# A change to a kernel

A Trainium2 kernel in raw Bass. Each change is traced through the code before it is run; then its result is given, and at the end why.

## The inputs

From the reference program:

~~~python
kernel_name = 'mk_decoder_preln_d2_seqx_r8_c7dfa6'
~~~

The reference program's inputs, by name, type and shape:

~~~text
x: float32 [32, 64, 128]
ctx_1024: float32 [32, 64, 128]
L0_attn_w_qkv: float32 [384, 128]
L0_attn_b_qkv: float32 [384]
L0_attn_ln_gamma: float32 [128]
L0_attn_ln_beta: float32 [128]
L0_xattn_w_q: float32 [128, 128]
L0_xattn_b_q: float32 [128]
L0_xattn_w_k: float32 [32, 128]
L0_xattn_b_k: float32 [32]
L0_xattn_w_v: float32 [32, 128]
L0_xattn_b_v: float32 [32]
L0_xattn_w_o: float32 [128, 128]
L0_xattn_b_o: float32 [128]
L0_ffn_gate_w: float32 [8, 128]
L0_ffn_lb_bias: float32 [8]
L0_ffn_expert_gate_w: float32 [8, 64, 128]
L0_ffn_expert_up_w: float32 [8, 64, 128]
L0_ffn_expert_down_w: float32 [8, 128, 64]
L0_ffn_shared_gate_w: float32 [128, 128]
L0_ffn_shared_up_w: float32 [128, 128]
L0_ffn_shared_down_w: float32 [128, 128]
L1_attn_Wkqv: float32 [16, 128, 264]
L1_attn_bkqv: float32 [16, 264]
L1_attn_Wp: float32 [128, 128]
L1_attn_bp: float32 [128]
L1_xattn_Wq: float32 [128, 128]
L1_xattn_bq: float32 [128]
L1_xattn_Wk: float32 [128, 128]
L1_xattn_bk: float32 [128]
L1_xattn_Wv: float32 [128, 128]
L1_xattn_bv: float32 [128]
L1_xattn_Wo: float32 [128, 128]
L1_xattn_bo: float32 [128]
L1_xattn_w1: float32 [64, 3]
L1_xattn_b1: float32 [64]
L1_xattn_w2: float32 [64, 64]
L1_xattn_b2: float32 [64]
L1_xattn_w3: float32 [1, 64]
L1_xattn_b3: float32 [1]
L1_ffn_w1: float32 [512, 128]
L1_ffn_conv_w: float32 [512, 1, 3]
L1_ffn_conv_b: float32 [512]
L1_ffn_w2: float32 [128, 512]
~~~

## The kernel

This version passes the check below. Parts that the changes do not touch are left out, as marked.

~~~python
from collections import namedtuple
from contextlib import ExitStack
import numpy as np
import concourse.bass as bass
from concourse import mybir
F32 = mybir.dt.float32
BF16 = mybir.dt.bfloat16
I32 = mybir.dt.int32
ALU = mybir.AluOpType
ACT = mybir.ActivationFunctionType
AX = mybir.AxisListType
B, S, D = 32, 64, 128
H, DH = 16, 8
P = 128
TILES = B * S // P
PAIRS = TILES // 2
TOK = 2 * P
PB = TOK // S
G = 4
# ... lines 20 to 29 left out
PACKS = {
# ... lines 31 to 37 left out
    "E": [("E_wq", D), ("E_wk", D), ("E_wv", D), ("E_bq", 1), ("E_bk", 1), ("E_bv", D), ("E_wo", D), ("E_bo", D),
          ("E_w1", P), ("E_b1", 1), ("E_w2", P), ("E_b2", 1), ("E_w3", 64), ("E_b3", 1),
# ... lines 40 to 45 left out
    def __init__(self, sem, base=0):
        self.sem, self.base = sem, base
    def at(self, n):
        return self.base + (max(n, 0) if isinstance(n, int) else n)
def offsets():
    at, width = {}, {}
# ... lines 52 to 59 left out
def build(nc, x_in, ctx_in, packs_in, out):
    at, width = offsets()
    with ExitStack() as ctx:
        def sb(name, shape, dt=F32):
            return ctx.enter_context(nc.sbuf_tensor(name, shape, dt))
# ... lines 65 to 83 left out
        def w(name, rows=P):
            pack, o, n = at[name]
            return wt[pack][0:rows, o:o + n]
# ... lines 87 to 104 left out
        vbd = sb("vbd", [P, PB, H // 2, 2, VW])
# ... lines 106 to 124 left out
        ksum = sb("ksum", [P, PB])
        bk64 = sb("bk64", [P, 1])
        ksb = sb("ksb", [P, PB, H])
# ... lines 128 to 131 left out
        feats = sb("feats", [3, PB * H])
        hid1 = sb("hid1", [P, PB * H])
        hid2 = sb("hid2", [P, PB * H])
# ... lines 135 to 173 left out
        psT = [ctx.enter_context(nc.psum_tensor(f"psT{i}", [P, 512], F32)) for i in range(2)]
# ... lines 175 to 181 left out
        hiddenbank = [psS[0], psS[1], psQ, psT[0], psT[1]]
        maskbank = [psS[0], psS[1], psT[0], psT[1]]
        downbank = [psV, psQ]
        psTb = [t[:, :].bitcast(BF16) for t in psT]
# ... lines 186 to 245 left out
        def pe_queries(pe, a, j):
            s = a.s
            pe.wait_ge(s.xT.sem, s.xT.at(j + 1))
            if a.wide:
                pe.wait_ge(s.pT.sem, s.pT.at(G * (j - 1)))
                pe.wait_ge(s.row.sem, s.row.at(j))
                for t in range(2):
                    o = psT[0][:, t * H:(t + 1) * H]
# ... lines 254 to 266 left out
        def pe_value_projection(pe, a, j):
# ... lines 268 to 273 left out
            for b in range(PB):
# ... lines 275 to 278 left out
        def act_tokens(act, a, j):
# ... lines 280 to 282 left out
            if a.affine:
                nc.scalar.activation(xT[:], psK[:, 0:TOK], ACT.Identity, bias=w("beta"), scale=w("gamma")).then_inc(s.xT.sem, 1)
            else:
                nc.scalar.activation(xT[:], psK[:, 0:TOK], ACT.Copy).then_inc(s.xT.sem, 1)
        def act_queries(act, a, j, units=range(G)):
            s = a.s
            if isinstance(j, int) and j == 0:
                act.wait_ge(kb[a.st].sem, kb[a.st].at(2))
            act.wait_ge(s.k_ps.sem, s.k_ps.at(j + 1))
            for g in units:
                act.wait_ge(s.scores.sem, s.scores.at(G * j + g - 3))
                nc.scalar.activation(qx[:, g, :], psK[:, 0:TOK], ACT.Identity, bias=querybias[:, g:g + 1],
                                     scale=w("groupmask")[:, g:g + 1]).then_inc(s.q.sem, 1)
        def act_plain_queries(act, a, j):
            act.wait_ge(e.mean_ps.sem, e.mean_ps.at(j))
            nc.scalar.activation(qT[:], psK[:, 0:TOK], ACT.Identity, bias=w(a.w + "_bq")).then_inc(e.q.sem, 1)
        def act_keys(act, a, j):
# ... lines 300 to 302 left out
            for h in range(HG):
                nc.scalar.activation(kx[:, h, :], psK[:, TOK:2 * TOK], ACT.Identity, bias=keybias[:, h:h + 1],
                                     scale=w("headmask")[:, h:h + 1]).then_inc(s.k.sem, 1)
        def dve_values(dve, a, j):
# ... lines 307 to 309 left out
            v = psV[:, 0:PB * 64].rearrange("p (b q d) -> p b q d", b=PB, d=DH)
            bias = w(a.w + "_bv").rearrange("p (e q d) -> p e q d", e=2, d=DH)
            for e in range(2):
                r = slice(64 * e, 64 * e + 64)
                nc.vector.tensor_tensor(vbd[r, :, :, e, 0:DH], v[r, :, :, :], bc(bias[r, e, :, :], 1, PB),
                                        ALU.add).then_inc(s.v.sem, 1)
        def pe_scores(pe, a, j, units):
# ... lines 317 to 320 left out
            for g in units:
                for b in range(PB):
# ... lines 323 to 325 left out
                    if b == PB - 1:
                        last.then_inc(s.scores.sem, 1)
        def dve_rowmax(dve, a, j, g):
            s = a.s
            if a is E1 and g == 0:
                dve.wait_ge(e.kept.sem, e.kept.at(j))
            dve.wait_ge(s.scores.sem, s.scores.at(G * j + g + 1))
            nc.vector.tensor_reduce(rowmax[:, g, :, :].rearrange("p t h -> p (t h)"),
                                    scorebank[g % 3][:, :].rearrange("p (r m) -> p r m", m=S), AX.X, ALU.max).then_inc(s.rowmax.sem, 1)
        def dve_shift(dve, a, j, g):
            s = a.s
            dve.wait_ge(s.rowmax.sem, s.rowmax.at(G * j + g + 1))
            dve.wait_ge(s.exp.sem, s.exp.at(G * j + g - 3))
            if a is E1:
                dve.wait_ge(e_stored[g].sem, e_stored[g].at(16 * j))
            nc.vector.tensor_tensor(shifted[:, g, :].rearrange("p (r m) -> p r m", m=S),
                                    scorebank[g % 3][:, :].rearrange("p (r m) -> p r m", m=S),
                                    bc(rowmax[:, g, :, :].rearrange("p t h -> p (t h)"), 2, S), ALU.subtract).then_inc(s.shift.sem, 1)
        def act_exp(act, a, j, g):
            s = a.s
            act.wait_ge(s.shift.sem, s.shift.at(G * j + g + 1))
            if a is E2:
                nc.scalar.activation(tempered[:, g, :], tempered[:, g, :], ACT.Exp, scale=a.scale).then_inc(s.exp.sem, 1)
                return
            if a is E1:
                act.wait_ge(e.z.sem, e.z.at(G * j + g - 3))
                act.wait_ge(e.sq.sem, e.sq.at(G * j + g - 3))
            else:
                act.wait_ge(s.tr.sem, s.tr.at(G * j + g - 3))
            nc.scalar.activation(probs[:, g, :], shifted[:, g, :], ACT.Exp, scale=a.scale).then_inc(s.exp.sem, 1)
        def pe_transpose(pe, a, j, g):
            s = a.s
            pe.wait_ge(s.exp.sem, s.exp.at(G * j + g + 1))
            for k in range(4):
                last = nc.tensor.transpose(psT[a.tbank(g)][:, k * P:(k + 1) * P], a.p[:, g, k * P:(k + 1) * P], ident)
            last.then_inc(s.tr.sem, 1)
        def act_probsT(act, a, j, g):
            s = a.s
            act.wait_ge(s.tr.sem, s.tr.at(G * j + g + 1))
            nc.scalar.activation(probsT[:, g % 2, :, :].rearrange("p k n -> p (k n)"), psT[a.tbank(g)][:, :],
                                 ACT.Copy).then_inc(s.pT.sem, 1)
# ... lines 367 to 430 left out
        slots = [psK[:, 0:TOK], psQ[:, 0:TOK], psT[1][:, 0:TOK]]
# ... lines 432 to 461 left out
        def pe_wide_scores(pe, a, j, g):
            s = a.s
            for h in range(HG * g, HG * g + HG):
# ... lines 465 to 469 left out
                for b in range(PB):
# ... lines 471 to 474 left out
        def act_wide_queries(act, a, j, heads_):
            s = a.s
            for h in heads_:
                act.wait_ge(s.q_ps.sem, s.q_ps.at(H * j + h + 1))
                act.wait_ge(s.scores.sem, s.scores.at(H * j + h - 2))
                nc.scalar.activation(qh[:, h % 3, :], slots[h % 3], ACT.Identity, bias=colq[:, h:h + 1]).then_inc(s.q.sem, 1)
        def act_rowterm(act, a, j):
# ... lines 482 to 484 left out
            nc.scalar.activation(rowterm[:].rearrange("p t h -> p (t h)"), psT[0][:, 0:2 * H], ACT.Copy).then_inc(s.row.sem, 1)
# ... lines 486 to 505 left out
        def dve_keysum(dve, a, j):
            s = a.s
            dve.wait_ge(s.k.sem, s.k.at(HG * j + HG))
            dve.wait_ge(e.q.sem, e.q.at(j + 1))
            nc.vector.tensor_reduce(ksum[:], psK[:, TOK:2 * TOK].rearrange("p (b m) -> p b m", m=S), AX.X, ALU.add).then_inc(e.ksum.sem, 1)
            dve.wait_ge(e.ksum.sem, e.ksum.at(j + 1))
            dve.wait_ge(e.mean_ps.sem, e.mean_ps.at(j))
            nc.vector.scalar_tensor_tensor(out=ksb[:], in0=bc(ksum[:], 2, H), scalar=bk64[:], in1=bc(w("E_headblk"), 1, PB),
                                           op0=ALU.add, op1=ALU.mult).then_inc(e.ksb.sem, 1)
        def pe_means(pe, a, j):
            pe.wait_ge(e.ksb.sem, e.ksb.at(j + 1))
            pe.wait_ge(e.q.sem, e.q.at(j + 1))
            pe.wait_ge(E2.s.v.sem, E2.s.v.at(2 * (j - 1)))
            for b in range(PB):
# ... lines 520 to 525 left out
            dve.wait_ge(e.feat_ps.sem, e.feat_ps.at(j))
            nc.vector.tensor_scalar(feat[:, 0, :, :], psV[:, 0:2 * H].rearrange("p (t h) -> p t h", h=H),
                                    1.0 / S, None, ALU.mult).then_inc(e.mean.sem, 1)
        def act_squares(act, a, j, g):
            s = a.s
            act.wait_ge(s.exp.sem, s.exp.at(G * j + g + 1))
            act.wait_ge(e.z2.sem, e.z2.at(G * j + g - 3))
            nc.scalar.activation(squares[:, g, :], probs[:, g, :], ACT.Square).then_inc(e.sq.sem, 1)
        def dve_sums(dve, a, j, g):
            s = a.s
            h4 = slice(HG * g, HG * g + HG)
            if g == 0:
                dve.wait_ge(e.var.sem, e.var.at(j))
            dve.wait_ge(s.exp.sem, s.exp.at(G * j + g + 1))
            nc.vector.tensor_reduce(esums[:, 0, :, h4], probs[:, g, :].rearrange("p (t h m) -> p t h m", t=2, m=S), AX.X,
                                    ALU.add).then_inc(e.z.sem, 1)
            dve.wait_ge(e.sq.sem, e.sq.at(G * j + g + 1))
            nc.vector.tensor_reduce(esums[:, 1, :, h4], squares[:, g, :].rearrange("p (t h m) -> p t h m", t=2, m=S), AX.X,
                                    ALU.add).then_inc(e.z2.sem, 1)
        def dve_keep(dve, a, j):
            dve.wait_ge(a.s.rowmax.sem, a.s.rowmax.at(G * j + G))
            dve.wait_ge(e.feat_ps.sem, e.feat_ps.at(j))
            nc.vector.tensor_scalar(feat[:, 1, :, :].rearrange("p t (g h) -> p t g h", h=HG),
                                    rowmax[:].rearrange("p g t h -> p t g h"), 1.0, None, ALU.mult).then_inc(e.kept.sem, 1)
        def dve_kept_softmax(dve, a, j, g):
            s = a.s
            dve.wait_ge(e_stored[g].sem, e_stored[g].at(16 * j + 16))
            dve.wait_ge(e.over_t.sem, e.over_t.at(j + 1))
            dve.wait_ge(s.tr.sem, s.tr.at(G * j + g - 3))
            nc.vector.tensor_tensor(tempered[:, g, :].rearrange("p (t h m) -> p t h m", t=2, m=S),
                                    kept[:, bass.ds(2 * j, 2), g * 256:(g + 1) * 256].rearrange("p t (h m) -> p t h m", m=S),
                                    bc(half_over_t[:, :, HG * g:HG * g + HG], 3, S), ALU.mult).then_inc(s.shift.sem, 1)
        def dve_variance(dve, j, step):
            z, z2 = esums[:, 0, :, :], esums[:, 1, :, :]
            if step == 0:
                dve.wait_ge(e.z.sem, e.z.at(G * j + G))
                nc.vector.reciprocal(recipz[:], z).then_inc(e.v.sem, 1)
            elif step < 3:
                dve.wait_ge(e.z2.sem, e.z2.at(G * j + G))
                dve.wait_ge(e.v.sem, e.v.at(3 * j + step))
                nc.vector.tensor_tensor(z2, z2, recipz[:], ALU.mult).then_inc(e.v.sem, 1)
            else:
                dve.wait_ge(e.v.sem, e.v.at(3 * j + 3))
                dve.wait_ge(e.feat_ps.sem, e.feat_ps.at(j))
                nc.vector.tensor_scalar(feat[:, 2, :, :], z2, 1.0 / S, 1.0 / (S - 1), ALU.subtract, ALU.mult).then_inc(e.var.sem, 1)
        def dve_features(dve, j):
            dve.wait_ge(e.feat_ps.sem, e.feat_ps.at(j + 1))
            dve.wait_ge(e.h_ps.sem, e.h_ps.at(2 * j))
            nc.vector.tensor_copy(feats[:], psT[1][0:3, 0:PB * H]).then_inc(e.feats.sem, 1)
        def dve_log_t(dve, j):
            dve.wait_ge(e.logt_ps.sem, e.logt_ps.at(j + 1))
            dve.wait_ge(e.inv_t.sem, e.inv_t.at(j))
            nc.vector.tensor_scalar(logt[:], psT[1][:, 0:2 * H].rearrange("p (t h) -> p t h", h=H), w("E_b3"),
                                    float(np.log(0.1)), ALU.add, ALU.max).then_inc(e.logt.sem, 1)
            dve.wait_ge(e.logt.sem, e.logt.at(j + 1))
            nc.vector.tensor_scalar(logt[:], logt[:], float(np.log(10.0)), None, ALU.min).then_inc(e.clipped.sem, 1)
        def dve_over_t(dve, j):
            dve.wait_ge(e.inv_t.sem, e.inv_t.at(j + 1))
            dve.wait_ge(E2.s.shift.sem, E2.s.shift.at(G * j))
            nc.vector.tensor_scalar(half_over_t[:], over_t[:], 0.5, None, ALU.mult).then_inc(e.over_t.sem, 1)
        def pe_features(pe, j):
            pe.wait_ge(e.var.sem, e.var.at(j + 1))
            pe.wait_ge(e.kept.sem, e.kept.at(j + 1))
            pe.wait_ge(e.mean.sem, e.mean.at(j + 1))
            pe.wait_ge(e.logt.sem, e.logt.at(j))
            for b in range(2):
                for f in range(3):
                    last = nc.tensor.matmul(psT[1][0:3, b * 2 * H:(b + 1) * 2 * H], w("E_featsel")[:, 9 * b + 3 * f:9 * b + 3 * f + 3],
                                            feat[:, f, :, :].rearrange("p t h -> p (t h)"), start=(f == 0), stop=(f == 2))
            last.then_inc(e.feat_ps.sem, 1)
        def pe_network(pe, j, layer):
            if layer == 0:
                pe.wait_ge(e.feats.sem, e.feats.at(j + 1))
                nc.tensor.matmul(psT[1][:, 0:PB * H], w("E_w1", 3), feats[:], start=True, stop=True).then_inc(e.h_ps.sem, 1)
            elif layer == 1:
                pe.wait_ge(e.h.sem, e.h.at(2 * j + 1))
                nc.tensor.matmul(psT[1][:, 0:PB * H], w("E_w2"), hid1[:], start=True, stop=True).then_inc(e.h_ps.sem, 1)
            else:
                pe.wait_ge(e.h.sem, e.h.at(2 * j + 2))
                for b in range(2):
# ... lines 606 to 614 stand in the diff
        def act_inverse_t(act, j):
            act.wait_ge(e.clipped.sem, e.clipped.at(j + 1))
            act.wait_ge(e.over_t.sem, e.over_t.at(j))
            nc.scalar.activation(over_t[:], logt[:], ACT.Exp, scale=-1.0).then_inc(e.inv_t.sem, 1)
        def pe_hidden_tokens(pe, j):
            pe.wait_ge(cn.normed.sem, cn.normed.at(2 * j + 2))
            pe.wait_ge(c.xT.sem, c.xT.at(j))
            for t in range(2):
                last = nc.tensor.transpose(psK[:, t * P:(t + 1) * P], xn[:, t, :], ident)
            last.then_inc(cn.xT_ps.sem, 1)
        def pe_router(pe, j, odd):
            pe.wait_ge(c.xT.sem, c.xT.at(j + 1))
            pe.wait_ge(c.logits.sem, c.logits.at(j))
            for t in range(2):
                last = nc.tensor.matmul(psO[:, t * E8:(t + 1) * E8], tokensT[odd][:, t * P:(t + 1) * P], w("C_gate"),
                                        start=True, stop=True)
            last.then_inc(c.logits_ps.sem, 1)
        def pe_hidden(pe, j, odd, chunks):
            for k in chunks:
                pe.wait_ge(c.hidden.sem, c.hidden.at(FC * j + k + 1 - FC))
                nc.tensor.matmul(hiddenbank[k][:, 0:TOK], w("C_wg")[:, k * P:(k + 1) * P], tokensT[odd][:], start=True, stop=True)
                nc.tensor.matmul(hiddenbank[k][:, TOK:2 * TOK], w("C_wu")[:, k * P:(k + 1) * P], tokensT[odd][:], start=True,
                                 stop=True).then_inc(c.gate_up.sem, 1)
        def act_hidden_tokens(act, j, odd):
            act.wait_ge(cn.xT_ps.sem, cn.xT_ps.at(j + 1))
            act.wait_ge(c.gate_up.sem, c.gate_up.at(FC * (j - 1)))
            nc.scalar.activation(tokensT[odd][:], psK[:, 0:TOK], ACT.Copy).then_inc(c.xT.sem, 1)
        def act_hidden(act, j, chunks):
            for k in chunks:
                act.wait_ge(c.gate_up.sem, c.gate_up.at(FC * j + k + 1))
                act.wait_ge(c.hidden.sem, c.hidden.at(FC * j + k + 1 - FC))
                nc.scalar.activation(silu[:, k, :], hiddenbank[k][:, 0:TOK], ACT.Silu).then_inc(c.silu.sem, 1)
        def dve_logits(dve, j):
            dve.wait_ge(c.logits_ps.sem, c.logits_ps.at(j + 1))
            nc.vector.tensor_tensor(logits[:, bass.ds(2 * j, 2), :], psO[:, 0:2 * E8].rearrange("p (t e) -> p t e", e=E8),
                                    bc(w("C_lb"), 1, 2), ALU.add).then_inc(c.logits.sem, 1)
        def dve_hidden(dve, j, chunks):
            for k in chunks:
                dve.wait_ge(c.silu.sem, c.silu.at(FC * j + k + 1))
                nc.vector.tensor_tensor(hidden[:, k, bass.ds(j * TOK, TOK)], silu[:, k, :], hiddenbank[k][:, TOK:2 * TOK],
                                        ALU.mult).then_inc(c.hidden.sem, 1)
        def route_dve(dve):
            seq = [0]
            def then(ins):
                seq[0] += 1
                ins.then_inc(c.route.sem, 1)
                dve.wait_ge(c.route.sem, c.route.at(seq[0]))
            def best(key, one):
                then(nc.vector.tensor_reduce(tok1[:], key, AX.X, ALU.max))
                then(nc.vector.tensor_tensor(eq[:], key, bc(tok1[:], 2, E8), ALU.is_equal))
                then(nc.vector.tensor_tensor(eq[:], eq[:], bc(w("C_first"), 1, TILES), ALU.mult))
                then(nc.vector.tensor_reduce(tok1[:], eq[:], AX.X, ALU.max))
                then(nc.vector.tensor_tensor(one, eq[:], bc(tok1[:], 2, E8), ALU.is_equal))
            dve.wait_ge(c.logits.sem, c.logits.at(PAIRS))
            then(nc.vector.tensor_scalar(key[:], logits[:], 17.0, None, ALU.min))
            best(key[:], hot1[:])
            then(nc.vector.scalar_tensor_tensor(out=key[:], in0=hot1[:], scalar=-1e30, in1=key[:], op0=ALU.mult, op1=ALU.add))
            best(key[:], hot2[:])
            dve.wait_ge(c.sig.sem, c.sig.at(1))
            then(nc.vector.tensor_tensor(eq[:], hot1[:], hot2[:], ALU.add))
            nc.vector.tensor_tensor(sel[:], hot1[:], hot2[:], ALU.add).then_inc(c.sel.sem, 1)
            then(nc.vector.tensor_tensor(key[:], eq[:], score[:], ALU.mult))
            then(nc.vector.tensor_reduce(tok1[:], key[:], AX.X, ALU.add))
            then(nc.vector.tensor_scalar(tok1[:], tok1[:], 1e-8, None, ALU.add))
            then(nc.vector.reciprocal(tok1[:], tok1[:]))
            then(nc.vector.tensor_tensor(key[:], key[:], bc(tok1[:], 2, E8), ALU.mult))
            then(nc.vector.tensor_reduce(tally[:, 0:E8], eq[:].rearrange("p t e -> p e t"), AX.X, ALU.add))
            then(nc.vector.tensor_reduce(tally[:, E8:2 * E8], key[:].rearrange("p t e -> p e t"), AX.X, ALU.add))
            nc.vector.memset(carrier[:], 0.0).then_inc(c.tally.sem, 1)
            dve.wait_ge(c.total_ps.sem, c.total_ps.at(1))
            then(nc.vector.tensor_scalar(total[:, 0:E8], psO[:, 0:E8], 1.0, None, ALU.max))
            then(nc.vector.reciprocal(total[:, 0:E8], total[:, 0:E8]))
            then(nc.vector.tensor_tensor(total[:, E8:2 * E8], total[:, 0:E8], psO[:, E8:2 * E8], ALU.mult))
            means = total[:, E8:2 * E8].rearrange("p (k e) -> p e k", e=2)
            wd = w("C_wd").rearrange("p (k d) -> p k d", k=FC)
            for half in range(2):
                r = slice(64 * half, 64 * half + 64)
                then(nc.vector.tensor_tensor(wd[r, 0:4, :], wd[r, 0:4, :], bc(means[r, half, :], 2, D), ALU.mult))
            nc.vector.memset(carrier[:], 0.0).then_inc(c.wd.sem, 1)
        def route_pe(pe):
# ... lines 695 to 782 left out
        def act_shifts(act, j):
            act.wait_ge(fn.xT_ps.sem, fn.xT_ps.at(j + 1))
            act.wait_ge(f.h_ps.sem, f.h_ps.at(2 * j))
# ... lines 786 to 790 left out
        def pe_conv(pe, j, t):
# ... lines 792 to 795 left out
            last.then_inc(f.h_ps.sem, 1)
        def dve_bias(dve, j, t):
            dve.wait_ge(f.h_ps.sem, f.h_ps.at(2 * j + t + 1))
# ... lines 799 to 874 left out
        def tempered_sync(sp):
            def step(i):
                if within(i, 0, PAIRS - 1):
                    sp.wait_ge(E1.s.k_ps.sem, E1.s.k_ps.at(i + 1))
                    sp.dma_start(cT[:], ctx_in[:, bass.ds((i + 1) * TOK, TOK)]).then_inc(E1.s.ctx.sem, 16)
                if within(i, 0, PAIRS):
                    sp.wait_ge(E2.s.v_ps.sem, E2.s.v_ps.at(i))
                    sp.dma_start(vT[:], ctx_in[:, bass.ds(i * TOK, TOK)]).then_inc(E2.s.vctx.sem, 16)
# ... lines 883 to 895 left out
        def over_bodies(eng, step, ahead=2):
# ... lines 897 to 899 left out
            for i in range(PAIRS - ahead, PAIRS):
                step(i, tokens=False, scores=i < PAIRS - 1)
        def attention_pe(pe, a):
            def step(i, before=True, tokens=True, scores=True):
                before = before and a.out_proj
                queries, tokens = scores and a.queries, tokens and a.queries
# ... lines 906 to 909 left out
                pe_transpose(pe, a, i, 0)
# ... lines 911 to 914 left out
                pe_transpose(pe, a, i, 1)
# ... lines 916 to 919 left out
                if tokens:
# ... lines 921 to 924 left out
                if tokens:
                    pe_queries(pe, a, i + 2)
                pe_transpose(pe, a, i, 2)
                pe_values(pe, a, i, 1)
                pe_transpose(pe, a, i, 3)
                pe_values(pe, a, i, 2)
                pe_values(pe, a, i, 3)
            def wide_step(i, before=True, tokens=True, scores=True):
# ... lines 933 to 936 left out
                for g in range(G):
                    pe_transpose(pe, a, i, g)
# ... lines 939 to 946 left out
                    if tokens and g == 3:
                        pe_tokens_transposed(pe, a, i + 2)
                    pe_values(pe, a, i, g)
                if tokens:
# ... lines 951 to 968 left out
        def attention_act(act, a):
            def front(i):
                if a.queries:
# ... lines 972 to 974 left out
                    else:
                        act_queries(act, a, i)
                        act_keys(act, a, i)
            def step(i, before=True, tokens=True, scores=True):
                tokens = tokens and a.queries
                if before and a.out_proj:
                    act_headsT(act, a, i - 1)
                act_probsT(act, a, i, 0)
                act_probsT(act, a, i, 1)
                if tokens:
                    act_tokens(act, a, i + 2)
                if scores:
                    act_exp(act, a, i + 1, 0)
                if tokens:
                    act_queries(act, a, i + 2, (0, 1))
                act_probsT(act, a, i, 2)
                act_probsT(act, a, i, 3)
                if tokens:
                    act_keys(act, a, i + 2)
                    act_queries(act, a, i + 2, (2, 3))
                if scores:
                    act_exp(act, a, i + 1, 1)
                    act_exp(act, a, i + 1, 2)
                    act_exp(act, a, i + 1, 3)
            def wide_step(i, before=True, tokens=True, scores=True):
                for g in range(G):
                    if scores:
                        act_wide_queries(act, a, i + 1, range(HG * g, HG * g + 2))
                    act_probsT(act, a, i, g)
                    if before and g == 1:
                        act_headsT(act, a, i - 1)
                    if scores:
                        act_wide_queries(act, a, i + 1, range(HG * g + 2, HG * g + 3))
                        if g:
                            act_exp(act, a, i + 1, g - 1)
                        act_wide_queries(act, a, i + 1, range(HG * g + 3, HG * g + HG))
                if tokens:
                    front(i + 2)
                if scores:
                    act_exp(act, a, i + 1, 3)
# ... lines 1015 to 1019 left out
            for g in range(G):
                if g == 3:
                    front(1)
                act_exp(act, a, 0, g)
# ... lines 1024 to 1029 left out
        def attention_dve(dve, a):
            def softmax(i, after_first, after_second, residual):
# ... lines 1032 to 1038 left out
                elif a.queries:
                    dve_rowmax(dve, a, i, 0)
                    dve_rowmax(dve, a, i, 1)
                    residual()
                    dve_shift(dve, a, i, 0)
                    after_first()
                    dve_rowmax(dve, a, i, 2)
                    dve_shift(dve, a, i, 1)
                    dve_rowmax(dve, a, i, 3)
                    dve_shift(dve, a, i, 2)
                    after_second()
                    dve_shift(dve, a, i, 3)
                else:
                    dve_kept_softmax(dve, a, i, 0)
                    after_first()
                    dve_kept_softmax(dve, a, i, 1)
                    dve_kept_softmax(dve, a, i, 2)
                    dve_kept_softmax(dve, a, i, 3)
            def step(i, before=True, tokens=True, scores=True):
                tokens = tokens and a.queries
                def residual(j):
                    if before and a.out_proj:
                        dve_residual(dve, a, j)
                def after_first():
                    if tokens and a.affine:
                        dve_norm_plain(dve, a, i + 3)
                    elif tokens and a.wide:
                        dve_norm_apply(dve, a, i + 2)
                    if not a.queries:
                        residual(i - 1)
                def after_second():
                    if tokens and not a.wide:
                        dve_norm_apply(dve, a, i + 3)
                    if a.wide:
                        residual(i - 1)
                if tokens:
                    dve_norm_stats(dve, a, i + (2 if a.wide else 3))
                if scores:
                    softmax(i + 1, after_first, after_second, lambda: residual(i - 1))
                if before and not scores:
                    residual(i - 1)
                dve_reciprocal(dve, a, i)
                if scores:
                    dve_values(dve, a, i + 1)
                dve_heads(dve, a, i)
                if not a.out_proj:
                    dve_residual(dve, a, i)
            if a.wide:
                maps_dve(dve)
            if a.st in kb:
                bias_copies(dve, a)
            if a.queries:
                dve_norm(dve, a, 0)
                dve_norm(dve, a, 1)
            softmax(0, lambda: None, lambda: None, lambda: None)
            dve_values(dve, a, 0)
            if a.queries and not a.wide:
                dve_norm(dve, a, 2)
            over_bodies(dve, step, 2 if a.wide else 3)
            if a.out_proj:
                dve_residual(dve, a, PAIRS - 1)
            dve.wait_ge(a.s.res.sem, a.s.res.at(PAIRS))
        def attention_pool(pool, a):
            def step(j):
                pool_norm(pool, a, j)
            def wide_step(j):
                pool_cmask(pool, a, j)
                pool_norm(pool, a, j + 2)
            if not a.queries:
                return
            if a.wide:
                pool.wait_ge(loads["D"].sem, loads["D"].at(16))
                pool_norm(pool, a, 0)
                pool_norm(pool, a, 1)
                over_pairs(pool, wide_step, PAIRS - 2)
                pool_cmask(pool, a, PAIRS - 2)
                pool_cmask(pool, a, PAIRS - 1)
            else:
                over_pairs(pool, step, PAIRS)
        def within(i, lo, hi):
            return lo <= i < hi if isinstance(i, int) else True
        def over_tempered(eng, step, last=PAIRS - 2):
            for i in range(3):
                step(i)
            with eng.Fori(3, last) as i:
                step(i)
            for i in range(last, PAIRS + 3):
                step(i)
        def tempered_pe(pe):
            def step(i):
                first, mlp, second, output = within(i, 0, PAIRS), within(i, 1, PAIRS + 1), within(i, 2, PAIRS + 2), within(i, 3, PAIRS + 3)
                tokens = within(i, 0, PAIRS - 1)
                if first:
# ... lines 1132 to 1157 stand in the diff
                    pe_values(pe, E2, i - 2, 0)
                    pe_transpose(pe, E2, i - 2, 1)
                if mlp:
                    pe_network(pe, i - 1, 0)
# ... lines 1162 to 1175 stand in the diff
        def tempered_act(act):
            def step(i):
                first, mlp, second, output = within(i, 0, PAIRS), within(i, 1, PAIRS + 1), within(i, 2, PAIRS + 2), within(i, 3, PAIRS + 3)
                tokens = within(i, 0, PAIRS - 1)
                def unit(g):
# ... lines 1181 to 1219 stand in the diff
            act_keys(act, E1, 0)
            over_tempered(act, step)
        def tempered_dve(dve):
            def step(i):
                first, mlp, second, output = within(i, 0, PAIRS), within(i, 1, PAIRS + 1), within(i, 2, PAIRS + 2), within(i, 3, PAIRS + 3)
                norm = within(i, 0, PAIRS - 2)
                def temper(g):
                    if second:
                        dve_kept_softmax(dve, E2, i - 2, g)
# ... lines 1229 to 1274 stand in the diff
                    dve_reciprocal(dve, E2, i - 2)
                if mlp:
# ... lines 1277 to 1286 stand in the diff
            dve_keysum(dve, E1, 0)
            over_tempered(dve, step)
            dve.wait_ge(E2.s.res.sem, E2.s.res.at(PAIRS))
        def over_twos(eng, step):
            step(0, 0)
            step(1, 1)
            with eng.Fori(1, PAIRS // 2 - 1) as i:
                step(2 * i, 0)
                step(2 * i + 1, 1)
            step(PAIRS - 2, 0)
            step(PAIRS - 1, 1, more=False)
        def experts_pe(pe):
            def hidden_step(j, odd, more=True):
                pe_router(pe, j, odd)
                pe_hidden(pe, j, odd, (0, 1))
                if more:
                    pe_hidden_tokens(pe, j + 1)
                pe_hidden(pe, j, odd, (2, 3, 4))
            def down_step(j, odd, more=True):
                if more:
                    pe_choices(pe, j + 1)
                pe_down(pe, j, odd, 0)
                if more:
                    pe_masks(pe, j + 1)
                pe_down(pe, j, odd, 1)
            pe_hidden_tokens(pe, 0)
            over_twos(pe, hidden_step)
            route_pe(pe)
            pe_choices(pe, 0)
            pe_masks(pe, 0)
            over_twos(pe, down_step)
        def experts_act(act):
            def hidden_step(j, odd, more=True):
                act_hidden(act, j, (0, 1))
                if more:
                    act_hidden_tokens(act, j + 1, 1 - odd)
                act_hidden(act, j, (2, 3, 4))
            def choices_copy(j):
                act.wait_ge(c.sel_ps.sem, c.sel_ps.at(j + 1))
                act.wait_ge(c.mask_ps.sem, c.mask_ps.at(4 * j))
                nc.scalar.activation(selT[:], psK[0:E8, 0:TOK], ACT.Copy).then_inc(c.selT.sem, 1)
            act_hidden_tokens(act, 0, 0)
            over_twos(act, hidden_step)
            act.wait_ge(c.logits.sem, c.logits.at(PAIRS))
            nc.scalar.activation(score[:], logits[:], ACT.Sigmoid).then_inc(c.sig.sem, 1)
            over_pairs(act, choices_copy, PAIRS)
        def experts_dve(dve):
            def hidden_step(j, norm=True):
                dve_logits(dve, j)
                dve_hidden(dve, j, (0, 1, 2))
                if norm:
                    dve_stage_norm(dve, cn, j + 2)
                dve_hidden(dve, j, (3, 4))
            def down_step(j, odd, more=True):
                if more:
                    dve_masked(dve, j + 1, 1 - odd)
                    if not isinstance(j, int) or j + 2 < PAIRS:
                        dve_pick(dve, j + 2)
                dve_down_residual(dve, j, odd)
            dve_stage_norm(dve, cn, 0)
            dve_stage_norm(dve, cn, 1)
            over_pairs(dve, hidden_step, PAIRS - 2)
            hidden_step(PAIRS - 2, norm=False)
            hidden_step(PAIRS - 1, norm=False)
            nc.vector.tensor_copy(selmat[:], w("C_sel", E8)).then_inc(c.selmat.sem, 1)
            dve.wait_ge(c.selmat.sem, c.selmat.at(1))
            route_dve(dve)
            dve.wait_ge(c.sel.sem, c.sel.at(1))
            dve_pick(dve, 0)
            dve_masked(dve, 0, 0)
            dve_pick(dve, 1)
            over_twos(dve, down_step)
            dve.wait_ge(c.res.sem, c.res.at(PAIRS))
        def dve_stage_norm(dve, n, j):
            norm_stats(dve, n, j, tile_of(x, j), n.rstd, j)
            norm_apply(dve, n, j, tile_of(x, j), xn, n.xT_ps, j)
        def stage_norm_pool(pool, n):
            over_pairs(pool, lambda j: norm_rstd(pool, n, j, n.normed, 2 * j), PAIRS)
        def convolved_pe(pe):
            weights_pe(pe)
# ... lines 1367 to 1429 left out
        E1 = attention("E1", wst="E", cross=True, values=False, out_proj=False)
        E2 = attention("E2", wst="E", cross=True, queries=False, scale=1.0, guard=True)
        e = sems("E", "q bk64 ksum ksb mean_ps mean sq z z2 kept var feat_ps feats h_ps h logt_ps logt clipped inv_t over_t v "
# ... lines 1433 to 1436 left out
        mapbank = [psS[0], psS[1], psT[0], psT[1]]
        e_stored = [e.stored0, e.stored1, e.stored2, e.stored3]
        f, fn = sems("F", "wstep wsum wsum_ps weights edges amax astep ainv xi clip xq xs h_ps biased silu hmax hstep hinv outstep "
# ... lines 1440 to 1525 left out
def layouts(i):
# ... lines 1527 to 1583 left out
    c.update({
# ... lines 1585 to 1587 left out
        "E_w1": square(i["L1_xattn_w1"].T), "E_b1": col(i["L1_xattn_b1"]), "E_w2": square(i["L1_xattn_w2"].T),
# ... lines 1589 to 1613 left out
~~~

## The check

Each version is built for the chip and then run in the instruction-level simulator with its race detector on. The run must end, and the outputs must be finite and agree with the reference within bounds. A version can fail by a data race, a semaphore race, a deadlock, NaN or inf, wrong values, a read of memory that it has not written, or a refusal by the build. The simulator fills memory that was never written with NaN and refuses most reads of bytes that still belong to an earlier tile.

## Change 1, to the kernel above

~~~diff
--- before.py
+++ after.py
@@ -606,9 +606,11 @@
                     last = nc.tensor.matmul(psT[1][64 * b:64 * b + 64, 0:2 * H], w("E_w3"), hid2[:, b * 2 * H:(b + 1) * 2 * H],
                                             start=True, stop=True)
                 last.then_inc(e.logt_ps.sem, 1)
-        def act_network(act, j):
-            act.wait_ge(e.h_ps.sem, e.h_ps.at(2 * j + 1))
-            nc.scalar.activation(hid1[:], psT[1][:, 0:PB * H], ACT.Gelu, bias=w("E_b1")).then_inc(e.h.sem, 1)
+        def act_network(act, j, layer):
+            if layer == 0:
+                act.wait_ge(e.h_ps.sem, e.h_ps.at(2 * j + 1))
+                nc.scalar.activation(hid1[:], psT[1][:, 0:PB * H], ACT.Gelu, bias=w("E_b1")).then_inc(e.h.sem, 1)
+                return
             act.wait_ge(e.h_ps.sem, e.h_ps.at(2 * j + 2))
             act.wait_ge(e.logt_ps.sem, e.logt_ps.at(j))
             nc.scalar.activation(hid2[:], psT[1][:, 0:PB * H], ACT.Gelu, bias=w("E_b2")).then_inc(e.h.sem, 1)
@@ -1132,26 +1134,29 @@
                     pe_scores(pe, E1, i, (0,))
                 if tokens:
                     pe_tokens_transposed(pe, E1, i + 1)
+                if second:
+                    pe_network(pe, i - 2, 1)
                 if output:
                     pe_headsT(pe, E2, i - 3, more=within(i, 3, PAIRS + 2))
                 if first:
                     pe_scores(pe, E1, i, (1,))
+                if second:
+                    pe_network(pe, i - 2, 2)
                 if tokens:
                     pe_queries(pe, E1, i + 1)
                 if first:
                     pe_scores(pe, E1, i, (2,))
-                if mlp:
-                    pe_features(pe, i - 1)
                 if output:
                     pe_out(pe, E2, i - 3)
                 if first:
                     pe_means(pe, E1, i)
-                if second:
-                    pe_transpose(pe, E2, i - 2, 0)
                 if mlp:
+                    pe_features(pe, i - 1)
                     if first:
                         pe.wait_ge(e.mean.sem, e.mean.at(i + 1))
                     pe_value_projection(pe, E2, i - 1)
+                if second:
+                    pe_transpose(pe, E2, i - 2, 0)
                 if first:
                     pe_scores(pe, E1, i, (3,))
                 if second:
@@ -1162,14 +1167,8 @@
                 if second:
                     pe_values(pe, E2, i - 2, 1)
                     pe_transpose(pe, E2, i - 2, 2)
-                if mlp:
-                    pe_network(pe, i - 1, 1)
-                if second:
                     pe_values(pe, E2, i - 2, 2)
                     pe_transpose(pe, E2, i - 2, 3)
-                if mlp:
-                    pe_network(pe, i - 1, 2)
-                if second:
                     pe_values(pe, E2, i - 2, 3)
             pe_front(pe, E1, 0)
             over_tempered(pe, step)
@@ -1181,39 +1180,42 @@
                     if first:
                         act_exp(act, E1, i, g)
                         act_squares(act, E1, i, g)
-                if second:
-                    act_exp(act, E2, i - 2, 0)
-                    act_exp(act, E2, i - 2, 1)
                 if tokens:
                     act_tokens(act, E1, i + 1)
+                    act_queries(act, E1, i + 1, (0,))
+                if second:
+                    act_network(act, i - 2, 1)
                 if output:
                     act_headsT(act, E2, i - 3)
                 if tokens:
-                    act_queries(act, E1, i + 1, (0, 1))
+                    act_queries(act, E1, i + 1, (1,))
                 if second:
-                    act_probsT(act, E2, i - 2, 0)
+                    act_inverse_t(act, i - 2)
                 unit(0)
+                if second:
+                    act_exp(act, E2, i - 2, 0)
                 if tokens:
                     act_queries(act, E1, i + 1, (2,))
+                if second:
+                    act_exp(act, E2, i - 2, 1)
+                    act_probsT(act, E2, i - 2, 0)
+                if tokens:
                     act_keys(act, E1, i + 1)
                     act_queries(act, E1, i + 1, (3,))
                     act_plain_queries(act, E1, i + 1)
                 if second:
-                    act_exp(act, E2, i - 2, 2)
                     act_probsT(act, E2, i - 2, 1)
                 unit(1)
                 if second:
-                    act_exp(act, E2, i - 2, 3)
-                if mlp:
-                    act_network(act, i - 1)
-                if second:
+                    act_exp(act, E2, i - 2, 2)
                     act_probsT(act, E2, i - 2, 2)
                 unit(2)
                 if second:
+                    act_exp(act, E2, i - 2, 3)
                     act_probsT(act, E2, i - 2, 3)
                 unit(3)
                 if mlp:
-                    act_inverse_t(act, i - 1)
+                    act_network(act, i - 1, 0)
             act_tokens(act, E1, 0)
             act_queries(act, E1, 0)
             act_plain_queries(act, E1, 0)
@@ -1229,46 +1231,50 @@
                 def variance(k):
                     if mlp:
                         dve_variance(dve, i - 1, k)
-                temper(0)
                 variance(0)
-                temper(1)
+                if first:
+                    dve_rowmax(dve, E1, i, 0)
                 variance(1)
                 if first:
-                    dve_rowmax(dve, E1, i, 0)
+                    dve_rowmax(dve, E1, i, 1)
                 variance(2)
                 if first:
-                    dve_rowmax(dve, E1, i, 1)
+                    dve_shift(dve, E1, i, 0)
                 variance(3)
-                if first:
-                    dve_shift(dve, E1, i, 0)
+                if second:
+                    dve_log_t(dve, i - 2)
                 if first:
                     dve_means(dve, E1, i)
                 if output:
                     dve_residual(dve, E2, i - 3)
-                temper(2)
                 if first:
                     dve_rowmax(dve, E1, i, 2)
+                if second:
+                    dve_over_t(dve, i - 2)
+                if first:
                     dve_shift(dve, E1, i, 1)
-                temper(3)
+                temper(0)
+                temper(1)
+                if mlp:
+                    dve_features(dve, i - 1)
                 if first:
                     dve_sums(dve, E1, i, 0)
                     dve_rowmax(dve, E1, i, 3)
                     dve_shift(dve, E1, i, 2)
-                if mlp:
-                    dve_features(dve, i - 1)
+                temper(2)
                 if first:
                     dve_shift(dve, E1, i, 3)
+                temper(3)
                 if norm:
                     dve_norm_stats(dve, E1, i + 2)
                 if first:
                     dve_sums(dve, E1, i, 1)
                 if norm:
                     dve_norm_apply(dve, E1, i + 2)
+                if within(i, 0, PAIRS - 1):
+                    dve_keysum(dve, E1, i + 1)
                 if first:
                     dve_sums(dve, E1, i, 2)
-                if mlp:
-                    dve_log_t(dve, i - 1)
-                if first:
                     dve_sums(dve, E1, i, 3)
                     dve_keep(dve, E1, i)
                 if second:
@@ -1277,10 +1283,6 @@
                     dve_values(dve, E2, i - 1)
                 if second:
                     dve_heads(dve, E2, i - 2)
-                if mlp:
-                    dve_over_t(dve, i - 1)
-                if within(i, 0, PAIRS - 1):
-                    dve_keysum(dve, E1, i + 1)
             bias_copies(dve, E1)
             dve_norm(dve, E1, 0)
             dve_norm(dve, E1, 1)
~~~

### Trace

1. The hunks in order, without judgement.
- `act_network` is split by `layer`: 0 writes `hid1`, 1 writes `hid2`. It touches `psT[1]`, `e.h_ps`, `e.h` and `e.logt_ps`.
- `tempered_pe`: `pe_network(i - 2, 1)` and `pe_network(i - 2, 2)` move one step later, around scores unit 1. `pe_features(i - 1)` goes after `pe_means`, and the first E2 transpose goes after the value projection.
- `tempered_pe`, tail: the old layers 1 and 2 of pair i-1 are dropped.
- `tempered_act`: E2 exps move later. `act_queries(..., (0,))` now comes before `act_network(act, i - 2, 1)`. `act_inverse_t(i - 2)` follows queries unit 1, and layer 0 of pair i-1 ends the step.
- `tempered_dve`: `dve_log_t` and `dve_over_t` go to pair i-2, the temper calls move later, `dve_features` moves, and `dve_keysum(i + 1)` goes before the sums of unit 2.

2. Constants. `TILES` = 32*64/128 = 16 and `PAIRS` = 8. `over_tempered` runs steps 0, 1, 2, a loop over 3 to 5, then 6 to 10. `tokens` holds for i = 0 to 6, `mlp` for 1 to 8, `second` for 2 to 9. No buffer is added, so no space sum is needed.

3. Counting on `e.h`. Is the order of increments still by pair? In step i ACT runs layer 1 of pair i-2, giving 2(i-2)+2 = 2i-2, then layer 0 of pair i-1, giving 2(i-1)+1 = 2i-1. `e.h_ps` on PE goes the same way. The counts stay monotone and match `e.h.at(2 * j + 1)` and `e.h.at(2 * j + 2)`.

4. Bank `psT[1]`. Could `pe_features(i - 1)` overwrite log t of pair i-2? It has `pe.wait_ge(e.logt.sem, e.logt.at(j))` with j = i-1, and `dve_log_t(i - 2)` increments that after reading the bank. Layer 0 waits `e.feats.at(j + 1)`, after DVE has read the features. Layer 1 waits `e.h.at(2 * j + 1)`, after ACT has read layer 0. Layer 2 waits `e.h.at(2 * j + 2)`. Every reuse inside this chain has a wait. The body of `tbank` is left out, so its share of the bank is not judged.

5. `hid1`, `hid2`, `feats`. Layer 0 of pair j writes `hid1` after `e.h_ps.at(2 * j + 1)`, which is past the layer-1 matmul of pair j-1. `hid2` is held by `e.logt_ps.at(j)`. `feats` is held by `e.h_ps.at(2 * j)`. These close.

6. `logt`, `over_t`, `half_over_t`. `dve_log_t` waits `e.inv_t.at(j)`, `act_inverse_t` waits `e.over_t.at(j)`, and `dve_over_t` waits `E2.s.shift.at(G * j)`. The tempering waits `e.over_t.at(j + 1)`; `dve_over_t(i - 2)` precedes `temper(0)` on DVE. These close too.

7. The cross-engine order in step i, ACT against PE. ACT's new head is:
 - `act_tokens(act, E1, i + 1)`
 - `act_queries(act, E1, i + 1, (0,))`
 - `act_network(act, i - 2, 1)`

 PE's new head is: scores 0, tokens transposed (i+1), `pe_network(pe, i - 2, 1)`, headsT, scores 1, `pe_network(pe, i - 2, 2)`, and only then `pe_queries(pe, E1, i + 1)`.

 Question: can ACT reach layer 1 before PE needs its result?

8. ACT's wait. `act_queries` has `act.wait_ge(s.k_ps.sem, s.k_ps.at(j + 1))` with j = i+1, and then reads `psK[:, 0:TOK]`. Who raises `k_ps`? The rest of `pe_queries` is left out. The printed lines still bound it: `act_tokens` reads transposed tokens from the same `psK[:, 0:TOK]` into `xT`, and `pe_queries` starts with `pe.wait_ge(s.xT.sem, s.xT.at(j + 1))`. `act_queries` and `act_plain_queries` read query projections there, and `k_ps` is the only PE-side projection wait ahead of the first. So `k_ps` for pair j must come after the query matmuls, which means from `pe_queries(j)`. The sync queue also waits for `E1.s.k_ps.at(i + 1)` before it overwrites `cT`, which fits.

9. PE's wait. `pe_network(i - 2, 2)` starts with `pe.wait_ge(e.h.sem, e.h.at(2 * j + 2))`. The increment to 2j+2 is made only by `act_network(j, 1)`, which stands after `act_queries(..., (0,))` on ACT. The Trainium skill, in its PSUM page, states that ScalarE's queue is strict FIFO; the wait in front of the queries cannot be passed by the later activation.

10. Numbers, first trips. Steps 0 and 1 have no `second`, so neither network call of the moved pair runs. Step 1 ends with `act_network(act, 0, 0)`, so `e.h` = 1. `pe_front` and steps 0 and 1 have run queries for pairs 0, 1 and 2, so E1 `k_ps` = 3.

 Step 2, PE:
 - tokens of pair 3 are transposed.
 - `pe_network(0, 1)` waits `e.h` >= 1, which is met; `e.h_ps` becomes 2.
 - scores unit 1 of pair 2 runs.
 - `pe_network(0, 2)` waits `e.h` >= 2.

 Step 2, ACT:
 - `act_tokens(3)` runs, so `xT` = 4.
 - `act_queries(3, (0,))` waits `k_ps` >= 4, and the value is 3.
 - `act_network(0, 1)`, which would raise `e.h` to 2, stands behind it.

 `pe_queries(3)`, which would raise `k_ps` to 4, stands behind PE's wait for `e.h` >= 2.

11. Does another engine open this? DVE and Pool issue neither the query matmul nor the GELU. No other printed line increments `e.h`. PE's wait is in its own instruction stream and is followed by `pe_queries`, whose matmuls also need `psK`; the skill allows PE to pull only weight loads ahead, with matmuls in program order. The cycle stays shut in step 2, and it repeats for any step with both `second` and `tokens`.

12. Remaining places. `dve_keysum(i + 1)` waits on keys and plain queries of ACT step i, which come before ACT's `unit(1)`, and on `mean_ps.at(i + 1)` from `pe_means(i)`; no sum of units 2 or 3 is needed for them. `dve_means(i)` needs `feat_ps.at(i)`, which `pe_features(i - 1)` raises once `dve_log_t(i - 2)` is done, and that comes earlier on DVE. No further cycle appears there.

13. Weighing. Steps 3 to 6 find ordered accesses in the network chain. Steps 8 to 11 give a wait cycle between PE and ACT in step 2, on every schedule: PE holds at `e.h` >= 2 and ACT at `k_ps` >= 4. No race or wrong value was found ahead of it. The forecast is a hang.

Verdict before the run: it deadlocks (chance of passing: 4 in 100).

### Result

The version deadlocked.

~~~text
DeadlockException: Deadlock detected!
simulate(): machine quiescent with 21 timeline(s) still parked — deadlock:
  Core 0: PE waits for ACT, ACT waits for PE.
  The program has branches, so an instruction said to be still to come may never run.
  Core 0: PE is stuck at I-7306 (Matmult, kernel.py:606): E_h (Sem185) is 1 and must be >= 2. ACT I-1570 (Activation, kernel.py:616) would add 1, but comes 3 instructions after I-1566, where ACT is stuck; 10 more instructions would add to it.
  Core 0: ACT is stuck at I-1566 (EventSemaphore, just before kernel.py:294): k_ps (Sem125) is 19 and must be >= 20. PE I-7311 (Matmult, kernel.py:261) would add 1, but comes 3 instructions after I-7306, where PE is stuck; 2 more instructions would add to it.
  Core 0: PL is stuck at I-8303 (FusedRegOps, just before kernel.py:210): vareps (Sem111) is 36 and must be >= 37. DVE I-3782 (TensorScalarPtr, kernel.py:206) would add 1, but comes 34 instructions after I-3724, where DVE is stuck; 6 more instructions would add to it.
  Core 0: DVE is stuck at I-3724 (EventSemaphore, just before kernel.py:578): E_logt_ps (Sem186) is 0 and must be >= 1. PE I-7307 (Matmult, kernel.py:606) would add 1, but comes 1 instruction after I-7
~~~

## Trying a fix

Step 10 found it: PE holds at `E_h` 1 of 2, ACT at `k_ps` 19 of 20. DVE's `E_logt_ps`, in the line that is cut, follows. GELU layer 1 must precede both early query units; placing them behind `act_headsT` also keeps their former order.

~~~diff
--- before.py
+++ after.py
@@ -1183,5 +1183,4 @@
                 if tokens:
                     act_tokens(act, E1, i + 1)
-                    act_queries(act, E1, i + 1, (0,))
                 if second:
                     act_network(act, i - 2, 1)
@@ -1189,5 +1188,5 @@
                     act_headsT(act, E2, i - 3)
                 if tokens:
-                    act_queries(act, E1, i + 1, (1,))
+                    act_queries(act, E1, i + 1, (0, 1))
                 if second:
                     act_inverse_t(act, i - 2)
~~~

Layer 1 now waits only for PE work ahead of `pe_network(pe, i - 2, 2)`, so PE reaches `pe_queries` and raises `k_ps`. Query order and totals stay the same, and no space is added. Later waits traced through tempering, features and transposes show no printed cycle. The left-out waits in `pe_scores`, `pe_values` and the choice of `tbank` could still hide a race or a second hang, but a pass is more likely. Chance of passing: 88 in 100.

The patched version passed the check.

The pass bears out that ACT's order, set against PE's, closed the cycle; the patched version was not run on a chip. The patch cures it. It gives up query unit 0's place ahead of layer 1 and, in the same edit, ahead of `act_headsT`; this message asks only for the first, and no run tests them apart. "GELU layer 1 must precede both early query units" is too strong: issuing `pe_queries` before `pe_network(pe, i - 2, 2)` would break the same cycle.

## Why change 1 failed

An instruction cannot run past an unmet wait ahead of it in its engine's stream; the code and the message show this rule. Before the change, all three network calls of a pair stood after that step's `pe_queries` on PE, and `act_network(act, i - 1)` stood after all the step's query units on ACT, so the two engines agreed. The change put `pe_network(pe, i - 2, 2)` ahead of `pe_queries` on PE, but query unit 0 ahead of `act_network(act, i - 2, 1)` on ACT. A chip would hang too (not run). The Trainium skill's hang-debugging page lists unsatisfiable semaphore waits as a cause.

The trace in hindsight. The forecast was right. Steps 8 to 11 decided it, and step 10 named the step, the pair and both waits.

Step 10's `k_ps` of 3 against 4 differs from the message's count by 16 on both sides, which is likely the semaphore's base. Its `e.h` of 1 against 2 matches directly.

Step 8 inferred, with the rest of `pe_queries` left out, that `pe_queries` raises `k_ps`; the message places the increment at line 261, behind PE's stuck matmul, which agrees. Step 4 left `tbank` open and step 12 expected no further cycle; the patched version's pass answers both for the simulator only, with the patched order on ACT.

To carry over. When a change moves calls across several engines' streams, list for each moved call, and for each call whose place relative to it changed, the wait it starts with and the increment behind it, on both engines, beginning at the first step where both run: two unmet waits, each standing ahead of the increment that the other needs, hang on every schedule if no other increment can meet either.
